# A change to a kernel

A Trainium2 kernel in raw Bass. Each change is traced through the code before it is run; then its result is given, and at the end why.

## The inputs

From the reference program:

~~~python
kernel_name = 'mk_audio_tower_d1_tok_audfeat1024_r4_bd32a4'
~~~

The reference program's inputs, by name, type and shape:

~~~text
x: float32 [16, 375, 256]
L0_tok_W: float32 [512, 256]
L0_tok_b: float32 [256]
L0_ffn_sim_matrix: float32 [256, 8]
L0_ffn_gates: float32 [8]
L0_ffn_q_proj: float32 [8, 256, 128]
L0_ffn_k_proj: float32 [8, 256, 128]
L0_ffn_v_proj: float32 [8, 256, 128]
L0_ffn_o_proj: float32 [8, 128, 256]
~~~

## The kernel

This version passes the check below. Parts that the changes do not touch are left out, as marked.

~~~python
import math
from contextlib import ExitStack
import concourse.bass as bass
from concourse import mybir
P = 128
ALU = mybir.AluOpType
ACT = mybir.ActivationFunctionType
F32 = mybir.dt.float32
F16 = mybir.dt.float16
AX_X = mybir.AxisListType.X
X_SCALE = 2.0 ** 6
LN_SCALE = 2.0 ** 11
W_SCALE = 2.0 ** 8
Q_SCALE = 2.0 ** 4
P_SCALE = 2.0 ** 13
LN_EPS = 1e-5
COS_EPS = 1e-8
NORM_EPS = 1e-12
MASKED = -1e30
def audio_tower_kernel(nc, x, tok_w, tok_b, sim_matrix, gates, q_proj, k_proj, v_proj, o_proj, out):
    B, T1, C = x.shape
    T = T1 - 1
    E, _, D = q_proj.shape
    NT = -(-T // P)
    TP = NT * P
    LAST = T - (NT - 1) * P
    NC = C // P
    PAIRS = NT * E // 2
    KEYS = [min((i + 1) * P, T) for i in range(NT)]
    S_OFF = [P * i * (i + 1) // 2 for i in range(NT)]
    PT_OFF = [sum(TP - P * jj for jj in range(j)) for j in range(NT)]
    PW = S_OFF[-1] + TP
    SCORE_SCALE = 1.0 / (Q_SCALE * Q_SCALE * math.sqrt(D))
    LOG_P = math.log(P_SCALE)
    with ExitStack() as ctx:
        def sb(name, shape, dt=F32):
            return ctx.enter_context(nc.sbuf_tensor(name, shape, dt))
        def sem(name):
            return ctx.enter_context(nc.semaphore(name))
# ... lines 40 to 55 left out
        def part(region, start, *dims):
            flat = region[:, start:start + math.prod(dims)]
            names = "abcd"[:len(dims)]
            sizes = {k: n for k, n in zip(names[1:], dims[1:])}
            return flat.rearrange(f"p ({' '.join(names)}) -> p {' '.join(names)}", **sizes)
# ... lines 61 to 65 left out
        moments = [sb(f"moments{n}", [P, NT, 2]) for n in (1, 2)]
        small = [sb(f"small{n}", [P, 6, NT]) for n in (1, 2)]
        xs = [part(region_b, n * NT * C, NT, C) for n in (0, 1)]
        xhl = [sb(f"xhl{n}", [P, 2, NT, C], F16) for n in (1, 2)]
        xT = [sb(f"xT{n}", [P, 2, NC, TP], F16) for n in (1, 2)]
        rnorm_row = sb("rnorm_row", [P, TP])
        inv_norms = part(region_a, 0, NT, TP)
        cosine = part(region_a, NT * TP, NT, T)
        exp1 = part(region_a, 2 * NT * TP, NT, T)
# ... lines 75 to 90 left out
        kT = sb("kT", [P, 2, TP], F16)
        vT = sb("vT", [P, 2, TP], F16)
        v_tok = sb("v_tok", [P, 2, NT, D], F16)
        scores = region_a[:, 3 * NT * TP:3 * NT * TP + PW]
# ... lines 95 to 107 left out
        stage_tok = part(region_b, E * C, 2, NC, C)
        stage_sim = sb("stage_sim", [P, 4, NC, E])
        sim_norm = sb("sim_norm", [P, 4, E])
        gate_tmp = sb("gate_tmp", [P, 3, E])
        read_x = sb("read_x", [B, C])
        read_xT = sb("read_xT", [P, NC, B])
        read_bias = sb("read_bias", [B, C])
        read_row = sb("read_row", [B, C])
        d_read = nc.dram_tensor("d_read", [B * C], F32, kind="Internal").ap()
        d_rnorm = nc.dram_tensor("d_rnorm", [B, TP], F32, kind="Internal").ap()
        d_mask = nc.dram_tensor("d_mask", [B, E * TP], F16, kind="Internal").ap()
        bank = [ctx.enter_context(nc.psum_tensor(f"bank{i}", [P, 512], F32)) for i in range(8)]
        qkv_bank = [bank[0], bank[1], bank[0]]
        out_bank = [bank[2], bank[3]]
        work = [bank[4], bank[5]]
        turn = [bank[6], bank[7]]
        def as16(b, n):
            return b[:, 0:n // 2].bitcast(F16)
        s_w_loaded = sem("w_loaded")
        s_wo_loaded = sem("wo_loaded")
        s_tok_loaded = sem("tok_loaded")
        s_small_loaded = sem("small_loaded")
        s_read_stored = sem("read_stored")
        s_read_loaded = sem("read_loaded")
        s_consts = sem("consts")
# ... lines 133 to 158 left out
        s_rn_stored = sem("rn_stored")
        s_rn_loaded = sem("rn_loaded")
        s_invn_ready = sem("invn_ready")
        s_dots_done = sem("dots_done")
        s_cos_ready = sem("cos_ready")
        s_exp1_full = sem("exp1_full")
        s_exp1_hi = sem("exp1_hi")
# ... lines 166 to 196 left out
        s_k_done = sem("k_done")
        s_v_done = sem("v_done")
        s_q_hi = sem("q_hi")
        s_q_lo = sem("q_lo")
        s_k_hi = sem("k_hi")
        s_k_lo = sem("k_lo")
        s_v_hi = sem("v_hi")
        s_v_lo = sem("v_lo")
        s_v_turned = sem("v_turned")
# ... lines 206 to 228 left out
        s_dve_passed = sem("dve_passed")
        s_sp_passed = sem("sp_passed")
        LOADS = 2
        N_SMALL = 16 * 5
        def tok_batches(loop_engine, body):
            body(0, 0, False)
            body(1, 1, False)
            with loop_engine.Fori(2, B - 3, 2) as i:
                body(i, 0, False)
                body(i + 1, 1, False)
            body(B - 2, 0, False)
            body(B - 1, 1, True)
        def pipeline(loop_engine, step):
            step(-1, 0, None, None, None)
            step(0, 1, 0, None, None)
            step(1, 2, 1, 0, None)
            step(2, 3, 2, 1, 0)
            with loop_engine.Fori(3, B - 1) as i:
                step(i, i + 1, i, i - 1, i - 2)
            step(B - 1, None, B - 1, B - 2, B - 3)
            step(B, None, None, B - 1, B - 2)
            step(B + 1, None, None, None, B - 1)
        RP = 8
        def later(b):
            return not isinstance(b, int) or b > 0
        block = ctx.enter_context(nc.Block())
        @block.sync
        def _(sp):
            def load(b, par, waits):
                if waits:
                    sp.wait_ge(s_in_turned, (b - 1) * NC).then_inc(s_sp_passed, 1)
                sem_in = s_x_loaded1 if par else s_x_loaded0
                sp.dma_start(xin[:, par, 0:NT - 1, :],
                             x[b, 1:1 + (NT - 1) * P, :].rearrange("(t p) c -> p t c", p=P)).then_inc(sem_in, 16)
                sp.dma_start(xin[0:LAST, par, NT - 1, :], x[b, 1 + (NT - 1) * P:T1, :]).then_inc(sem_in, 16)
# ... lines 264 to 281 left out
            def store(n, t):
                sp.wait_ge(s_pair_added, n * NT * E + (t + 1) * E).then_inc(s_sp_passed, 1)
                rows = P if t < NT - 1 else LAST
                sp.dma_start(out[n, t * P:t * P + rows, :], h[0:rows, n, t, :]).then_inc(s_stored, 16)
            def step(i, g, f, m, n):
                if g is not None:
                    sp.wait_ge(s_rnorm1, g + 1).then_inc(s_sp_passed, 1)
                    sp.dma_start(d_rnorm[g, :].rearrange("(p t) -> p t", p=P), small[0][:, 5, :]).then_inc(s_rn_stored, 16)
                    sp.wait_ge(s_rn_stored, 16 * (g + 1)).then_inc(s_sp_passed, 1)
                    if later(g):
                        sp.wait_ge(s_invn_ready, NT * g).then_inc(s_sp_passed, 1)
                    sp.dma_start(rnorm_row[:, :], d_rnorm[g, :].partition_broadcast(P)).then_inc(s_rn_loaded, 16)
                if f is not None:
                    sp.wait_ge(s_mask_row, f + 1).then_inc(s_sp_passed, 1)
                    sp.dma_start(d_mask[f, :].rearrange("(e t) -> e t", e=E), maskT[:, :]).then_inc(s_mask_stored, 16)
                    sp.wait_ge(s_mask_stored, 16 * (f + 1)).then_inc(s_sp_passed, 1)
                    if later(f):
                        sp.wait_ge(s_xm_ready, E * f).then_inc(s_sp_passed, 1)
                    sp.dma_start(mask_all[:, :, :].rearrange("p e t -> p (e t)"),
                                 d_mask[f, :].partition_broadcast(P)).then_inc(s_mask_loaded, 16)
                if n is not None:
                    for t in range(NT):
                        store(n, t)
# ... lines 305 to 307 left out
        def _(pool):
# ... lines 309 to 319 left out
            g.memset(causal[:, :], 0.0)
            for b in (qT, kT, vT, aoT):
                g.memset(b[:, :, :], 0.0)
            g.memset(exp2_hl[:, :, :], 0.0)
# ... lines 324 to 331 left out
            g.tensor_tensor(sim_norm[:, 1, :], sim_norm[:, 0, :],
                            p_half[:, 0:1].broadcast_to([P, E]), ALU.pow).then_inc(s_setup_pool, 1)
            def norm_rows(n, b, scale, floor):
                sm, v, chain = small[n], moments[n][:, :, 1], (s_pool1, s_pool2)[n]
                per = 5
                pool.wait_ge((s_moments1, s_moments2)[n], NT * (b + 1)).then_inc(s_pool_passed, 1)
                g.tensor_scalar(sm[:, 0, :], v, LN_EPS, None, ALU.add).then_inc(chain, 1)
                pool.wait_ge(chain, per * b + 1).then_inc(s_pool_passed, 1)
                g.tensor_tensor(sm[:, 1, :], sm[:, 0, :], m_half[:, :], ALU.pow).then_inc(chain, 1)
                pool.wait_ge(chain, per * b + 2).then_inc(s_pool_passed, 1)
                g.tensor_scalar(sm[:, 4, :], sm[:, 1, :], LN_SCALE, None, ALU.mult).then_inc((s_scale1, s_scale2)[n], 1)
                g.tensor_tensor(sm[:, 2, :], v, sm[:, 1, :], ALU.mult).then_inc(chain, 1)
                pool.wait_ge(chain, per * b + 3).then_inc(s_pool_passed, 1)
                g.tensor_tensor(sm[:, 3, :], sm[:, 2, :], sm[:, 1, :], ALU.mult).then_inc(chain, 1)
                pool.wait_ge(chain, per * b + 4).then_inc(s_pool_passed, 1)
                g.tensor_scalar(sm[:, 2, :], sm[:, 3, :], C * scale, floor * scale, ALU.mult, ALU.max).then_inc(chain, 1)
                pool.wait_ge(chain, per * b + 5).then_inc(s_pool_passed, 1)
                if n == 0 and later(b):
                    pool.wait_ge(s_rn_stored, 16 * b).then_inc(s_pool_passed, 1)
                    pool.wait_ge(s_invn_ready, NT * b).then_inc(s_pool_passed, 1)
                g.tensor_tensor(sm[:, 5, :], sm[:, 2, :], m_half[:, :], ALU.pow).then_inc((s_rnorm1, s_rnorm2)[n], 1)
            def low_1(b):
                pool.wait_ge(s_hi1, b + 1).then_inc(s_pool_passed, 1)
                if later(b):
                    pool.wait_ge(s_att_done, NT * b).then_inc(s_pool_passed, 1)
                g.tensor_tensor(xhl[0][:, 1, :, :], xs[0][:, :, :], xhl[0][:, 0, :, :],
                                ALU.subtract).then_inc(s_lo1, 1)
            def route_weights(b):
                at = [0]
                per = 6
                def after(ins):
                    ins.then_inc(s_weigh_pool, 1)
                    at[0] += 1
                    pool.wait_ge(s_weigh_pool, per * b + at[0]).then_inc(s_pool_passed, 1)
                mask = lg[:, 8, :, :]
                pool.wait_ge(s_mask_ready, 2 * (b + 1)).then_inc(s_pool_passed, 1)
                after(g.tensor_tensor(lg[:, 9, :, :], lg[:, 4, :, :], mask, ALU.mult))
                after(g.tensor_scalar(lg[:, 7, :, :], mask, -1.0, 1e9, ALU.add, ALU.mult))
                after(g.tensor_tensor(lg[:, 9, :, :], lg[:, 9, :, :], lg[:, 7, :, :], ALU.add))
                pool.wait_ge(s_weigh_dve, 3 * b + 1).then_inc(s_pool_passed, 1)
                after(g.tensor_tensor(lg[:, 6, :, :], lg[:, 9, :, :],
                                      row3[:, 2, :].unsqueeze(2).broadcast_to([P, NT, E]), ALU.subtract))
                pool.wait_ge(s_weigh_dve, 3 * b + 3).then_inc(s_pool_passed, 1)
                after(g.tensor_tensor(lg[:, 9, :, :], lg[:, 7, :, :],
                                      row3[:, 4, :].unsqueeze(2).broadcast_to([P, NT, E]), ALU.mult))
                after(g.tensor_tensor(route_w[:, b, :, :], lg[:, 9, :, :], mask, ALU.mult))
                assert at[0] == per
            def step(i, g1, f, m, n):
                if f is not None:
                    if later(f):
                        pool.wait_ge(s_h2_ready, NT * f).then_inc(s_pool_passed, 1)
                    g.tensor_scalar(hx_scaled[:, :, :], xs[0][:, :, :], 1.0 / LN_SCALE, None, ALU.mult).then_inc(s_hx_s, 1)
                    pool.wait_ge(s_hx_s, f + 1).then_inc(s_pool_passed, 1)
                    g.tensor_tensor(hx[:, :, :], hx_scaled[:, :, :], h[:, f, :, :], ALU.add).then_inc(s_hx_ready, 1)
                    for t in range(NT):
                        pool.wait_ge(s_exp1_hi, NT * f + t + 1).then_inc(s_pool_passed, 1)
                        g.tensor_tensor(exp1_hl[:, 1, t, 0:T], exp1[:, t, :], exp1_hl[:, 0, t, 0:T],
                                        ALU.subtract).then_inc(s_exp1_lo, 1)
                if g1 is not None:
                    norm_rows(0, g1, 1.0, 1e-38)
                if n is not None:
                    pool.wait_ge(s_exp2_hi, NT * (n + 1)).then_inc(s_pool_passed, 1)
                    if later(n):
                        pool.wait_ge(s_pT_lo_turned, n).then_inc(s_pool_passed, 1)
                    for i in range(NT):
                        sl = slice(S_OFF[i], S_OFF[i] + KEYS[i])
                        last = g.tensor_tensor(exp2_hl[:, 1, sl], exp2[:, sl], exp2_hl[:, 0, sl], ALU.subtract)
                    last.then_inc(s_exp2_lo, 1)
                if f is not None:
                    norm_rows(1, f, LN_SCALE ** 4, NORM_EPS * NORM_EPS)
                if g1 is not None:
                    low_1(g1)
                if f is not None:
                    route_weights(f)
            pool.wait_ge(s_h_ready, B).then_inc(s_pool_passed, 1)
            pool.wait_ge(s_setup_dve, 9).then_inc(s_pool_passed, 1)
            pipeline(pool, step)
        @block.scalar
        def _(act):
            a = nc.scalar
            for n, w in enumerate((q_proj, k_proj, v_proj)):
                for c in range(NC):
                    act.dma_start(stage_qkv[:, n, c, :, :],
                                  w[:, c * P:(c + 1) * P, :].rearrange("e p d -> p e d")).then_inc(s_w_loaded, 16)
            act.dma_start(stage_o[:, :].rearrange("p (e c) -> p e c", e=E),
                          o_proj.rearrange("e d c -> d e c")).then_inc(s_wo_loaded, 16)
            act.wait_ge(s_tok_loaded, 16)
            a.activation(w_tok[:, 0, :, :], stage_tok[:, 0, :, :], ACT.Copy, scale=W_SCALE).then_inc(s_wsplit_hi, 1)
            def split_in(b, par):
                for c in range(NC):
                    act.wait_ge(s_in_turned, NC * b + c + 1)
                    if c == 0 and (not isinstance(b, int) or b >= 2):
                        act.wait_ge(s_tok_done, b - 1)
                    a.activation(xinT[:, par, 0, c, :], turn[c][:, 0:TP], ACT.Copy, scale=X_SCALE).then_inc(s_in_hi, 1)
            def gelu(b, par):
                act.wait_ge(s_pre_ready, 2 * (b + 1))
                a.activation(h[:, b, 0:NT - 1, :], pre[:, par, 0:NT - 1, :], ACT.Gelu)
                a.activation(h[0:LAST, b, NT - 1, :], pre[0:LAST, par, NT - 1, :], ACT.Gelu).then_inc(s_h_ready, 1)
            def body(b, par, last):
                if not last:
                    split_in(b + 1, 1 - par)
                gelu(b, par)
# ... lines 434 to 445 left out
            a.activation(gate_tmp[:, 1, :], gate_tmp[:, 0, :], ACT.Exp, scale=-1.0).then_inc(s_wsplit_hi, 1)
            def high(n, b):
                act.wait_ge((s_xs1, s_xs2)[n], NT * (b + 1))
                if later(b):
                    act.wait_ge((s_att_done, s_turned2_hi)[n], (NT, 1)[n] * b)
                a.activation(xhl[n][:, 0, :, :], xs[n][:, :, :], ACT.Copy).then_inc((s_hi1, s_hi2)[n], 1)
            def head_high(dst, src, done, count, ready, waits, scale):
                act.wait_ge(done, count)
                for q, v in waits:
                    act.wait_ge(q, v)
                a.activation(dst[:, 0, 0:T], src[:, 0:T], ACT.Copy, scale=scale).then_inc(ready, 1)
            qkv_out = 1.0 / (LN_SCALE * W_SCALE) * Q_SCALE
            def step(i, g1, f, m, n):
                if n is not None:
                    head_high(vT, qkv_bank[2], s_v_done, E * (n + 1), s_v_hi,
                              [(s_v_turned, n)] if later(n) else [], qkv_out)
                if f is not None:
                    act.wait_ge(s_turned1_hi, f + 1)
                    if later(f):
                        act.wait_ge(s_dots_done, NT * f)
                    a.activation(xT[0][:, 0, :, :].rearrange("p c t -> p (c t)"), as16(turn[0], NC * TP),
                                 ACT.Copy).then_inc(s_T1_hi, 1)
                    for t in range(NT):
                        act.wait_ge(s_cos_ready, NT * f + t + 1)
                        if t == 0 and later(f):
                            act.wait_ge(s_exp1_lo, NT * f)
                            act.wait_ge(s_att_done, NT * f)
                            act.wait_ge(s_sum1_s, f)
# ... lines 474 to 478 left out
                if n is not None:
# ... lines 480 to 496 left out
                    a.activation(pT[:, 0, :], as16(turn[1], PW), ACT.Copy).then_inc(s_pT_hi, 1)
                    head_high(aoT, out_bank[1], s_pv_done, n + 1, s_ao_hi,
                              [(s_pair_done, PAIRS * n)] if later(n) else [], 1.0 / (P_SCALE * Q_SCALE))
                if f is not None:
                    high(1, f)
                if m is not None:
                    head_high(qT, qkv_bank[0], s_q_done, m + 1, s_q_hi,
                              [(s_scores_done, NT * m)] if later(m) else [], qkv_out)
                if f is not None:
                    act.wait_ge(s_turned2_hi, f + 1)
                    if later(f):
                        act.wait_ge(s_xm_ready, E * f)
                    a.activation(xT[1][:, 0, :, :].rearrange("p c t -> p (c t)"), as16(turn[0], NC * TP),
                                 ACT.Copy).then_inc(s_T2_hi, 1)
                if g1 is not None:
                    high(0, g1)
                if f is not None:
                    act.wait_ge(s_mask_turned, f + 1)
                    if later(f):
                        act.wait_ge(s_mask_stored, 16 * f)
                    a.activation(maskT[:, :], as16(turn[1], TP)[0:E, :], ACT.Copy).then_inc(s_mask_row, 1)
                    act.wait_ge(s_weigh_pool, 6 * f + 4)
                    a.activation(lg[:, 7, :, :], lg[:, 6, :, :], ACT.Exp).then_inc(s_route_exp, 1)
                if m is not None:
                    head_high(kT, qkv_bank[1], s_k_done, m + 1, s_k_hi,
                              [(s_scores_done, NT * m)] if later(m) else [], qkv_out)
            act.wait_ge(s_consts, 2)
            pipeline(act, step)
        @block.vector
        def _(dve):
            v = nc.vector
            v.memset(xin[96:P, :, NT - 1, :], 0.0).then_inc(s_zeroed, 1)
            v.memset(h[96:P, :, NT - 1, :], 0.0).then_inc(s_zeroed, 1)
            dve.wait_ge(s_wsplit_hi, 1)
            v.scalar_tensor_tensor(w_tok[:, 1, :, :].rearrange("p c n -> p (c n)"),
                                   stage_tok[:, 0, :, :].rearrange("p c n -> p (c n)"), W_SCALE,
                                   w_tok[:, 0, :, :].rearrange("p c n -> p (c n)"),
                                   ALU.mult, ALU.subtract).then_inc(s_wsplit_lo, 1)
            dve.wait_ge(s_setup_pe, 1)
            v.tensor_copy(read_xT[:, :, :].rearrange("p c b -> p (c b)"), bank[2][:, 0:NC * B]).then_inc(s_setup_dve, 1)
            dve.wait_ge(s_small_loaded, N_SMALL)
            v.tensor_tensor(stage_sim[:, 1, :, :], stage_sim[:, 0, :, :], stage_sim[:, 0, :, :],
                            ALU.mult).then_inc(s_setup_dve, 1)
            dve.wait_ge(s_setup_pe, 2)
            v.tensor_tensor(read_row[:, :], bank[2][0:B, 0:C], read_bias[:, :], ALU.add).then_inc(s_setup_dve, 1)
            dve.wait_ge(s_setup_pe, 3)
            v.memset(gate_tmp[:, 2, :], 1.0).then_inc(s_setup_dve, 1)
            v.tensor_copy(sim_norm[:, 0, :], bank[3][:, 0:E]).then_inc(s_setup_dve, 1)
            def split_low(b, par):
                for c in range(NC):
                    dve.wait_ge(s_in_hi, NC * b + c + 1)
                    v.scalar_tensor_tensor(xinT[:, par, 1, c, :], turn[c][:, 0:TP], X_SCALE, xinT[:, par, 0, c, :],
                                           ALU.mult, ALU.subtract).then_inc(s_in_lo, 1)
            def add_read(b, par):
                dve.wait_ge(s_tok_done, b + 1)
                if not isinstance(b, int) or b >= 2:
                    dve.wait_ge(s_h_ready, b - 1)
                for lo, n, src in ((0, NT - 1, tok_bank[par][0]), (NT - 1, 1, tok_bank[par][1])):
                    v.scalar_tensor_tensor(
                        pre[:, par, lo:lo + n, :], src[:, 0:n * C].rearrange("p (t c) -> p t c", t=n),
                        1.0 / (X_SCALE * W_SCALE), read_add[:, b, :].unsqueeze(1).broadcast_to([P, n, C]),
                        ALU.mult, ALU.add).then_inc(s_pre_ready, 1)
            tok_bank = [[bank[0], bank[1]], [bank[4], bank[5]]]
            def body(b, par, last):
                if not last:
                    split_low(b + 1, 1 - par)
                add_read(b, par)
# ... lines 564 to 567 left out
            v.tensor_scalar(sim_norm[:, 2, :], sim_norm[:, 1, :], NORM_EPS, 1.0 / LN_SCALE, ALU.max,
                            ALU.mult).then_inc(s_setup_dve, 1)
            dve.wait_ge(s_setup_dve, 6)
            v.reciprocal(sim_norm[:, 3, :], sim_norm[:, 2, :]).then_inc(s_routed_dve, 1)
            dve.wait_ge(s_routed_dve, 1)
            v.tensor_tensor(stage_sim[:, 3, :, :], stage_sim[:, 0, :, :],
                            sim_norm[:, 3, :].unsqueeze(1).broadcast_to([P, NC, E]), ALU.mult).then_inc(s_setup_dve, 1)
            for n in range(3):
                dve.wait_ge(s_wsplit_hi, n + 2)
                v.scalar_tensor_tensor(w_qkv[:, 1, n, :, :, :].rearrange("p c e d -> p (c e d)"),
                                       stage_qkv[:, n, :, :, :].rearrange("p c e d -> p (c e d)"), W_SCALE,
                                       w_qkv[:, 0, n, :, :, :].rearrange("p c e d -> p (c e d)"),
                                       ALU.mult, ALU.subtract).then_inc(s_wsplit_lo, 1)
            dve.wait_ge(s_wsplit_hi, 5)
            v.scalar_tensor_tensor(w_o[:, 1, :], stage_o[:, :], W_SCALE, w_o[:, 0, :],
                                   ALU.mult, ALU.subtract).then_inc(s_wsplit_lo, 1)
            dve.wait_ge(s_wsplit_hi, 6)
            v.tensor_tensor(w_sim[:, :, 1, :], stage_sim[:, 3, :, :], w_sim[:, :, 0, :],
# ... lines 586 to 590 left out
            def norm_stats(n, b):
                st, mo = (s_stats1, s_stats2)[n], (s_moments1, s_moments2)[n]
                for t in range(NT):
                    v.bn_stats(stats[n][:, t, :], h[:, b, t, :]).then_inc(st, 1)
                for t in range(NT):
                    dve.wait_ge(st, NT * b + t + 1).then_inc(s_dve_passed, 1)
                    v.bn_aggr(moments[n][:, t, :], stats[n][:, t, :]).then_inc(mo, 1)
            def norm_apply(n, b):
                dve.wait_ge((s_scale1, s_scale2)[n], b + 1)
                if later(b):
                    dve.wait_ge((s_lo1, s_lo2)[n], b)
                if n == 0 and later(b):
                    dve.wait_ge(s_hx_ready, b).then_inc(s_dve_passed, 1)
                for t in range(NT):
                    v.tensor_scalar(xs[n][:, t, :], h[:, b, t, :], moments[n][:, t, 0:1], small[n][:, 4, t:t + 1],
                                    ALU.subtract, ALU.mult).then_inc((s_xs1, s_xs2)[n], 1)
            def head_low(dst, src, hi, count, ready, scale):
                dve.wait_ge(hi, count)
                v.scalar_tensor_tensor(dst[:, 1, 0:T], src[:, 0:T], scale, dst[:, 0, 0:T],
                                       ALU.mult, ALU.subtract).then_inc(ready, 1)
            qkv_out = 1.0 / (LN_SCALE * W_SCALE) * Q_SCALE
            def add_pair(n, p):
                t, e0 = p // (E // 2), 2 * (p % (E // 2))
                dve.wait_ge(s_pair_done, PAIRS * n + p + 1)
                for k in range(2):
                    if k or e0:
                        dve.wait_ge(s_pair_added, NT * E * n + 2 * p + k)
                    v.scalar_tensor_tensor(h[:, n, t, :], out_bank[p % 2][:, k * C:(k + 1) * C],
                                           out_w[:, t, e0 + k:e0 + k + 1], h[:, n, t, :],
                                           ALU.mult, ALU.add).then_inc(s_pair_added, 1)
            def route(b):
                at = [0]
                def after(ins):
                    ins.then_inc(s_route_dve, 1)
                    at[0] += 1
                    dve.wait_ge(s_route_dve, RP * b + at[0])
                L, M = lg[:, 2, :, :], lg[:, 3, :, :]
# ... lines 628 to 636 left out
                after(v.tensor_tensor(lg[:, 1, :, :], lg[:, 0, :, :],
                                      small[1][:, 5, :].unsqueeze(2).broadcast_to([P, NT, E]), ALU.mult))
                if later(b):
                    dve.wait_ge(s_weigh_pool, 6 * b)
# ... lines 641 to 646 left out
                after(v.tensor_tensor(cmp[:, 2, :, :], cmp[:, 1, :, :],
                                      lower[:, :, :].rearrange("p a b -> p (a b)").unsqueeze(1).broadcast_to([P, NT, E * E]),
                                      ALU.mult))
                v.tensor_scalar(row3[:, 1, :], row3[:, 0, :], 0.0, None, ALU.is_equal)
                after(v.tensor_tensor(cmp[:, 3, :, :], cmp[:, 2, :, :], cmp[:, 0, :, :], ALU.add))
                after(v.tensor_reduce(lg[:, 5, :, :].rearrange("p t e -> p (t e)"),
                                      cmp[:, 3, :, :].rearrange("p t (a b) -> p (t a) b", a=E), AX_X, ALU.add))
                after(v.scalar_tensor_tensor(lg[:, 0, :, :], lg[:, 5, :, :], 2.0,
                                             row3[:, 1, :].unsqueeze(2).broadcast_to([P, NT, E]),
                                             ALU.is_lt, ALU.mult))
                if later(b):
                    dve.wait_ge(s_mask_turned, b)
# ... lines 659 to 661 left out
            def mask_tokens(b, e):
                if e == 0:
                    dve.wait_ge(s_mask_loaded, 16 * (b + 1))
                    dve.wait_ge(s_T2_hi, b + 1)
                    dve.wait_ge(s_T2_lo, b + 1)
                if later(b):
                    dve.wait_ge(s_v_done, E * (b - 1) + e + 1)
                v.tensor_tensor(xm[:, e, :, 0:T], xT[1][:, :, :, 0:T].rearrange("p a c t -> p (a c) t"),
                                mask_all[:, e, 0:T].unsqueeze(1).broadcast_to([P, 2 * NC, T]),
                                ALU.mult).then_inc(s_xm_ready, 1)
            def step(i, g1, f, m, n):
                def pairs(a, b):
                    if n is not None:
                        for p in range(a, b):
                            add_pair(n, p)
                if n is not None:
                    head_low(vT, qkv_bank[2], s_v_hi, n + 1, s_v_lo, qkv_out)
                if f is not None:
                    dve.wait_ge(s_turned1_lo, f + 1)
                    v.tensor_copy(xT[0][:, 1, :, :].rearrange("p c t -> p (c t)"),
                                  as16(turn[1], NC * TP)).then_inc(s_T1_lo, 1)
                    dve.wait_ge(s_rn_loaded, 16 * (f + 1)).then_inc(s_dve_passed, 1)
                    for t in range(NT):
                        v.tensor_scalar(inv_norms[:, t, :].rearrange("p (a b) -> p a b", a=NT),
                                        rnorm_row[:, :].rearrange("p (b a) -> p a b", a=NT), small[0][:, 5, t:t + 1],
                                        1.0 / COS_EPS, ALU.mult, ALU.min).then_inc(s_invn_ready, 1)
                    for t in range(NT):
                        dve.wait_ge(s_invn_ready, NT * f + t + 1)
                        dve.wait_ge(s_dots_done, NT * f + t + 1)
                        if t == 0 and later(f):
                            dve.wait_ge(s_exp1_hi, NT * f)
                        v.tensor_tensor(cosine[:, t, :], work[t % 2][:, 0:T], inv_norms[:, t, 0:T],
                                        ALU.mult).then_inc(s_cos_ready, 1)
                if n is not None:
                    for i in range(NT):
                        dve.wait_ge(s_scores_done, NT * n + i + 1).then_inc(s_dve_passed, 1)
                        if i == 0 and later(n):
                            dve.wait_ge(s_exp2_hi, NT * n).then_inc(s_dve_passed, 1)
                            dve.wait_ge(s_negmax_ready, n).then_inc(s_dve_passed, 1)
                        v.tensor_tensor_reduce(scores[:, S_OFF[i]:S_OFF[i] + KEYS[i]], out_bank[i % 2][:, 0:KEYS[i]],
                                               causal[:, TP - P - i * P:TP - P - i * P + KEYS[i]], 1.0, -3e38,
                                               ALU.add, ALU.max, row_max[:, i:i + 1]).then_inc(s_scores_out, 1)
                if g1 is not None:
                    norm_stats(0, g1)
                if n is not None:
                    dve.wait_ge(s_v_turned, n + 1)
                    if later(n):
                        dve.wait_ge(s_pv_done, n)
                    v.tensor_copy(v_tok[:, :, :, :].rearrange("p a t d -> p (a t d)"),
                                  as16(turn[0], 2 * NT * D)).then_inc(s_v_tok_ready, 1)
                if f is not None:
                    dve.wait_ge(s_exp1_full, NT * (f + 1))
                    v.tensor_scalar(sum1_scaled[:, :], sum1[:, :], LN_SCALE, None, ALU.mult).then_inc(s_sum1_s, 1)
                    dve.wait_ge(s_sum1_s, f + 1)
                    v.reciprocal(inv_sum1[:, :], sum1_scaled[:, :]).then_inc(s_sum1_i, 1)
                    dve.wait_ge(s_sum1_i, f + 1).then_inc(s_dve_passed, 1)
                    dve.wait_ge(s_hx_ready, f + 1).then_inc(s_dve_passed, 1)
                    for t in range(NT):
                        dve.wait_ge(s_att_done, NT * f + t + 1)
                        v.scalar_tensor_tensor(h[:, f, t, :], work[(t + 1) % 2][:, 0:C], inv_sum1[:, t:t + 1],
                                               hx[:, t, :], ALU.mult, ALU.add).then_inc(s_h2_ready, 1)
                    dve.wait_ge(s_h2_ready, NT * (f + 1)).then_inc(s_dve_passed, 1)
                    norm_stats(1, f)
                if g1 is not None:
                    norm_apply(0, g1)
                if n is not None:
                    dve.wait_ge(s_pT_lo_turned, n + 1)
                    v.tensor_copy(pT[:, 1, :], as16(turn[0], PW)).then_inc(s_pT_lo, 1)
                if f is not None:
                    norm_apply(1, f)
                if n is not None:
                    head_low(aoT, out_bank[1], s_ao_hi, n + 1, s_ao_lo, 1.0 / (P_SCALE * Q_SCALE))
                    v.tensor_scalar(sum2_scaled[:, :], sum2[:, :], W_SCALE / P_SCALE, None,
                                    ALU.mult).then_inc(s_sum2_s, 1)
                if f is not None:
                    dve.wait_ge(s_hi2, f + 1)
                    if later(f):
# ... lines 739 to 741 left out
                if n is not None:
# ... lines 743 to 745 left out
                    v.tensor_tensor(out_w[:, :, :], route_w[:, n, :, :],
                                    inv_sum2[:, :].unsqueeze(2).broadcast_to([P, NT, E]),
                                    ALU.mult).then_inc(s_out_w_ready, 1)
                    dve.wait_ge(s_out_w_ready, n + 1)
                if m is not None:
                    head_low(qT, qkv_bank[0], s_q_hi, m + 1, s_q_lo, qkv_out)
                if f is not None:
                    dve.wait_ge(s_turned2_lo, f + 1)
# ... lines 754 to 756 left out
                if f is not None:
                    route(f)
                pairs(1, 3)
                if f is not None:
                    dve.wait_ge(s_weigh_pool, 6 * f + 3)
                    v.tensor_reduce(row3[:, 2, :], lg[:, 9, :, :], AX_X, ALU.max).then_inc(s_weigh_dve, 1)
                pairs(3, 4)
                if f is not None:
                    dve.wait_ge(s_route_exp, f + 1)
                    v.tensor_reduce(row3[:, 3, :], lg[:, 7, :, :], AX_X, ALU.add).then_inc(s_weigh_dve, 1)
                    dve.wait_ge(s_weigh_dve, 3 * f + 2)
                    v.reciprocal(row3[:, 4, :], row3[:, 3, :]).then_inc(s_weigh_dve, 1)
                pairs(4, 5)
                if m is not None:
                    head_low(kT, qkv_bank[1], s_k_hi, m + 1, s_k_lo, qkv_out)
                pairs(5, 6)
                for e in range(E):
                    if e < 6:
                        pairs(6 + e, 7 + e)
                    if f is not None:
                        mask_tokens(f, e)
            dve.wait_ge(s_h_ready, B)
            dve.wait_ge(s_consts, 2)
            pipeline(dve, step)
        @block.tensor
        def _(pe):
            t_ = nc.tensor
            tok_bank = [[bank[0], bank[1]], [bank[4], bank[5]]]
            pe.wait_ge(s_consts, 1)
            pe.wait_ge(s_small_loaded, N_SMALL)
            for c in range(NC):
                last = t_.transpose(bank[2][:, c * B:(c + 1) * B], read_x[:, c * P:(c + 1) * P], ident[0:B, 0:B])
            last.then_inc(s_setup_pe, 1)
            pe.wait_ge(s_tok_loaded, 16)
            pe.wait_ge(s_setup_dve, 1)
            for c in range(NC):
                last = t_.matmul(bank[2][0:B, 0:C], read_xT[:, c, :], stage_tok[:, 1, c, :],
                                 start=(c == 0), stop=(c == NC - 1))
            last.then_inc(s_setup_pe, 1)
            pe.wait_ge(s_setup_dve, 2)
            pe.wait_ge(s_consts, 2)
            for c in range(NC):
                last = t_.matmul(bank[3][:, 0:E], ones[:, :], stage_sim[:, 1, c, :], start=(c == 0), stop=(c == NC - 1))
            last.then_inc(s_setup_pe, 1)
            def turn_in(b, par):
                pe.wait_ge(s_x_loaded1 if par else s_x_loaded0, 16 * LOADS * (b // 2 + 1) if isinstance(b, int)
                           else (b + (2 - par)) * (8 * LOADS))
                for c in range(NC):
                    if later(b):
                        pe.wait_ge(s_in_lo, NC * (b - 1) + c + 1)
                    for t in range(NT):
                        last = t_.transpose(turn[c][:, t * P:(t + 1) * P], xin[:, par, t, c * P:(c + 1) * P], ident[:, :])
                    last.then_inc(s_in_turned, 1)
# ... lines 810 to 822 left out
            def body(b, par, last):
                if not last:
                    turn_in(b + 1, 1 - par)
                project(b, par)
# ... lines 827 to 829 left out
            def turn_rows(n, b, part, dst, done):
                for c in range(NC):
                    for t in range(NT):
                        last = t_.transpose(as16(dst, NC * TP)[:, c * TP + t * P:c * TP + (t + 1) * P],
                                            xhl[n][:, part, t, c * P:(c + 1) * P], ident16[:, :])
                last.then_inc(done, 1)
            def split_product(dst, left, right, starts, stops, done=None):
                k = 0
                for lp, rp in ((0, 0), (0, 1), (1, 0)):
                    last = t_.matmul(dst, left[lp], right[rp], start=(starts and k == 0), stop=(stops and k == 2),
                                     skip_group_check=True)
                    k += 1
                if done is not None:
                    last.then_inc(done, 1)
            def unit(m, which, e):
                done = (s_q_done, s_k_done, s_v_done)[which]
                if which == 0:
                    pe.wait_ge(s_xm_ready, E * m + e + 1)
                if e == 0:
                    if which == 0 and later(m):
                        pe.wait_ge(s_v_lo, m)
                    if which == 1 and later(m):
                        pe.wait_ge(s_k_lo, m)
                    if which == 2:
                        pe.wait_ge(s_q_lo, m + 1)
                dst = qkv_bank[which][:, 0:T]
                for c in range(NC):
                    split_product(dst, [w_qkv[:, p, which, c, e, :] for p in range(2)],
                                  [xm[:, e, p * NC + c, 0:T] for p in range(2)],
                                  e == 0 and c == 0, e == E - 1 and c == NC - 1,
                                  done if (e == E - 1 or which == 2) and c == NC - 1 else None)
            def dots(f, t):
                if t == 0:
                    pe.wait_ge(s_T1_hi, f + 1)
                    pe.wait_ge(s_T1_lo, f + 1)
                    if later(f):
                        pe.wait_ge(s_h2_ready, NT * f)
                if t == 2:
                    pe.wait_ge(s_cos_ready, NT * f + 1)
                for c in range(NC):
                    split_product(work[t % 2][:, 0:T], [xT[0][:, p, c, t * P:(t + 1) * P] for p in range(2)],
                                  [xT[0][:, p, c, 0:T] for p in range(2)], c == 0, c == NC - 1,
                                  s_dots_done if c == NC - 1 else None)
            def attend(f, t):
                if t == 0:
                    pe.wait_ge(s_exp1_lo, NT * (f + 1))
                    pe.wait_ge(s_cos_ready, NT * (f + 1))
                if t == 2:
                    pe.wait_ge(s_h2_ready, NT * f + 1)
                for j in range(NT):
                    split_product(work[(t + 1) % 2][:, 0:C], [exp1_hl[:, p, j, t * P:(t + 1) * P] for p in range(2)],
                                  [xhl[0][:, p, j, :] for p in range(2)], j == 0, j == NT - 1,
                                  s_att_done if j == NT - 1 else None)
            def logits(f):
                pe.wait_ge(s_T2_hi, f + 1)
                pe.wait_ge(s_T2_lo, f + 1)
                for t in range(NT):
                    dst = turn[0][:, t * 2 * E:(t + 1) * 2 * E]
                    for c in range(NC):
                        t_.matmul(dst, xT[1][:, 0, c, t * P:(t + 1) * P], w_sim[:, c, :, :].rearrange("p a e -> p (a e)"),
                                  start=(c == 0), stop=False, skip_group_check=True)
                    for c in range(NC):
                        last = t_.matmul(dst[:, 0:E], xT[1][:, 1, c, t * P:(t + 1) * P], w_sim[:, c, 0, :],
                                         start=False, stop=(c == NC - 1), skip_group_check=True)
                last.then_inc(s_logits_done, 1)
            def turn_mask(f):
                pe.wait_ge(s_mask_ready, 2 * (f + 1))
                pe.wait_ge(s_T2_lo, f + 1)
                for t in range(NT):
                    last = t_.transpose(as16(turn[1], TP)[0:E, t * P:(t + 1) * P], mask16[:, t, :], ident16[:, :])
                last.then_inc(s_mask_turned, 1)
            def score(n, i):
                if i == 0:
                    pe.wait_ge(s_q_lo, n + 1)
                    pe.wait_ge(s_k_lo, n + 1)
                    if later(n):
                        pe.wait_ge(s_pair_added, NT * E * n)
                if i == 2:
                    pe.wait_ge(s_scores_out, NT * n + 1)
                split_product(out_bank[i % 2][:, 0:KEYS[i]], [qT[:, p, i * P:(i + 1) * P] for p in range(2)],
                              [kT[:, p, 0:KEYS[i]] for p in range(2)], True, True, s_scores_done)
            def turn_v(n):
                pe.wait_ge(s_v_hi, n + 1)
                pe.wait_ge(s_v_lo, n + 1)
                for p in range(2):
                    for t in range(NT):
                        last = t_.transpose(as16(turn[0], 2 * NT * D)[:, (p * NT + t) * D:(p * NT + t + 1) * D],
                                            vT[:, p, t * P:(t + 1) * P], ident16[:, :])
                last.then_inc(s_v_turned, 1)
            def turn_probs(n):
                pe.wait_ge(s_exp2_hi, NT * (n + 1))
                pe.wait_ge(s_exp2_lo, n + 1)
                pe.wait_ge(s_v_tok_ready, n + 1)
                for p, dst, done in ((0, turn[1], s_pT_hi_turned), (1, turn[0], s_pT_lo_turned)):
                    for i in range(NT):
                        for j in range(i + 1):
                            at = PT_OFF[j] + (i - j) * P
                            last = t_.transpose(as16(dst, PW)[:, at:at + P],
                                                exp2_hl[:, p, S_OFF[i] + j * P:S_OFF[i] + (j + 1) * P], ident16[:, :])
                    last.then_inc(done, 1)
            def probs_v(n):
                pe.wait_ge(s_pT_hi, n + 1)
                pe.wait_ge(s_pT_lo, n + 1)
                for j in range(NT):
                    nq = T - j * P
                    split_product(out_bank[1][:, j * P:T], [v_tok[:, p, j, :] for p in range(2)],
                                  [pT[:, p, PT_OFF[j]:PT_OFF[j] + nq] for p in range(2)], j == 0, j == NT - 1,
                                  s_pv_done if j == NT - 1 else None)
            def pair(n, p):
                t, q = p // (E // 2), p % (E // 2)
                if p == 0:
                    pe.wait_ge(s_ao_hi, n + 1)
                    pe.wait_ge(s_ao_lo, n + 1)
                if p >= 2:
                    pe.wait_ge(s_pair_added, NT * E * n + 2 * (p - 1))
                elif later(n):
                    pe.wait_ge(s_pair_added, NT * E * n - 2 * (1 - p))
                split_product(out_bank[p % 2][:, :], [aoT[:, k, t * P:(t + 1) * P] for k in range(2)],
                              [w_o[:, k, 2 * q * C:(2 * q + 2) * C] for k in range(2)], True, True, s_pair_done)
            def step(i, g1, f, m, n):
                def F(fn, *a):
                    if f is not None:
                        fn(f, *a)
                def M(*us):
                    if m is not None:
                        for u in us:
                            unit(m, u // E, u % E)
                def N(fn, *a):
                    if n is not None:
                        fn(n, *a)
                if f is not None:
                    pe.wait_ge(s_hi1, f + 1)
                    if later(f):
                        pe.wait_ge(s_logits_out, f)
                        pe.wait_ge(s_mask_row, f)
                    turn_rows(0, f, 0, turn[0], s_turned1_hi)
                    pe.wait_ge(s_lo1, f + 1)
                    turn_rows(0, f, 1, turn[1], s_turned1_lo)
                M(0)
                F(dots, 0)
                F(dots, 1)
                M(1)
                F(dots, 2)
                N(score, 0)
                N(score, 1)
                M(2, 3)
                N(score, 2)
                if f is not None:
                    pe.wait_ge(s_T1_hi, f + 1)
                elif n == B - 2:
                    pe.wait_ge(s_logits_out, B)
                    pe.wait_ge(s_mask_row, B)
                N(turn_v)
# ... lines 983 to 1017 left out
_INS = ['x', 'L0_tok_W', 'L0_tok_b', 'L0_ffn_sim_matrix', 'L0_ffn_gates', 'L0_ffn_q_proj', 'L0_ffn_k_proj',
        'L0_ffn_v_proj', 'L0_ffn_o_proj']
def kernel(**inputs):
# ... lines 1021 to 1026 left out
    for name in _INS:
        a = _np.ascontiguousarray(inputs[name])
        arrays[f"in_{name}_dram"] = a
        args.append(nc.dram_tensor(f"in_{name}_dram", a.shape, _mybir.dt.from_np(a.dtype), kind="ExternalInput").ap())
    B, T1, C = inputs['x'].shape
    args.append(nc.dram_tensor("out_0_dram", (B, T1 - 1, C), _mybir.dt.from_np(_np.dtype('float32')),
# ... lines 1033 to 1037 left out
~~~

## The check

Each version is built for the chip and then run in the instruction-level simulator with its race detector on. The run must end, and the outputs must be finite and agree with the reference within bounds. A version can fail by a data race, a semaphore race, a deadlock, NaN or inf, wrong values, a read of memory that it has not written, or a refusal by the build. The simulator fills memory that was never written with NaN and refuses most reads of bytes that still belong to an earlier tile.

## Change 1, to the kernel above

~~~diff
--- before.py
+++ after.py
@@ -117,7 +117,7 @@
         d_rnorm = nc.dram_tensor("d_rnorm", [B, TP], F32, kind="Internal").ap()
         d_mask = nc.dram_tensor("d_mask", [B, E * TP], F16, kind="Internal").ap()
         bank = [ctx.enter_context(nc.psum_tensor(f"bank{i}", [P, 512], F32)) for i in range(8)]
-        qkv_bank = [bank[0], bank[1], bank[0]]
+        qkv_bank = [bank[0], bank[1], bank[5]]
         out_bank = [bank[2], bank[3]]
         work = [bank[4], bank[5]]
         turn = [bank[6], bank[7]]
@@ -387,8 +387,6 @@
                         pool.wait_ge(s_exp1_hi, NT * f + t + 1).then_inc(s_pool_passed, 1)
                         g.tensor_tensor(exp1_hl[:, 1, t, 0:T], exp1[:, t, :], exp1_hl[:, 0, t, 0:T],
                                         ALU.subtract).then_inc(s_exp1_lo, 1)
-                if g1 is not None:
-                    norm_rows(0, g1, 1.0, 1e-38)
                 if n is not None:
                     pool.wait_ge(s_exp2_hi, NT * (n + 1)).then_inc(s_pool_passed, 1)
                     if later(n):
@@ -400,9 +398,11 @@
                 if f is not None:
                     norm_rows(1, f, LN_SCALE ** 4, NORM_EPS * NORM_EPS)
                 if g1 is not None:
+                    norm_rows(0, g1, 1.0, 1e-38)
+                if f is not None:
+                    route_weights(f)
+                if g1 is not None:
                     low_1(g1)
-                if f is not None:
-                    route_weights(f)
             pool.wait_ge(s_h_ready, B).then_inc(s_pool_passed, 1)
             pool.wait_ge(s_setup_dve, 9).then_inc(s_pool_passed, 1)
             pipeline(pool, step)
@@ -456,9 +456,6 @@
                 a.activation(dst[:, 0, 0:T], src[:, 0:T], ACT.Copy, scale=scale).then_inc(ready, 1)
             qkv_out = 1.0 / (LN_SCALE * W_SCALE) * Q_SCALE
             def step(i, g1, f, m, n):
-                if n is not None:
-                    head_high(vT, qkv_bank[2], s_v_done, E * (n + 1), s_v_hi,
-                              [(s_v_turned, n)] if later(n) else [], qkv_out)
                 if f is not None:
                     act.wait_ge(s_turned1_hi, f + 1)
                     if later(f):
@@ -508,8 +505,6 @@
                         act.wait_ge(s_xm_ready, E * f)
                     a.activation(xT[1][:, 0, :, :].rearrange("p c t -> p (c t)"), as16(turn[0], NC * TP),
                                  ACT.Copy).then_inc(s_T2_hi, 1)
-                if g1 is not None:
-                    high(0, g1)
                 if f is not None:
                     act.wait_ge(s_mask_turned, f + 1)
                     if later(f):
@@ -517,9 +512,13 @@
                     a.activation(maskT[:, :], as16(turn[1], TP)[0:E, :], ACT.Copy).then_inc(s_mask_row, 1)
                     act.wait_ge(s_weigh_pool, 6 * f + 4)
                     a.activation(lg[:, 7, :, :], lg[:, 6, :, :], ACT.Exp).then_inc(s_route_exp, 1)
+                if g1 is not None:
+                    high(0, g1)
                 if m is not None:
                     head_high(kT, qkv_bank[1], s_k_done, m + 1, s_k_hi,
                               [(s_scores_done, NT * m)] if later(m) else [], qkv_out)
+                    head_high(vT, qkv_bank[2], s_v_done, E * (m + 1), s_v_hi,
+                              [(s_v_turned, m)] if later(m) else [], qkv_out)
             act.wait_ge(s_consts, 2)
             pipeline(act, step)
         @block.vector
@@ -674,17 +673,10 @@
                     if n is not None:
                         for p in range(a, b):
                             add_pair(n, p)
-                if n is not None:
-                    head_low(vT, qkv_bank[2], s_v_hi, n + 1, s_v_lo, qkv_out)
                 if f is not None:
                     dve.wait_ge(s_turned1_lo, f + 1)
                     v.tensor_copy(xT[0][:, 1, :, :].rearrange("p c t -> p (c t)"),
                                   as16(turn[1], NC * TP)).then_inc(s_T1_lo, 1)
-                    dve.wait_ge(s_rn_loaded, 16 * (f + 1)).then_inc(s_dve_passed, 1)
-                    for t in range(NT):
-                        v.tensor_scalar(inv_norms[:, t, :].rearrange("p (a b) -> p a b", a=NT),
-                                        rnorm_row[:, :].rearrange("p (b a) -> p a b", a=NT), small[0][:, 5, t:t + 1],
-                                        1.0 / COS_EPS, ALU.mult, ALU.min).then_inc(s_invn_ready, 1)
                     for t in range(NT):
                         dve.wait_ge(s_invn_ready, NT * f + t + 1)
                         dve.wait_ge(s_dots_done, NT * f + t + 1)
@@ -722,8 +714,6 @@
                                                hx[:, t, :], ALU.mult, ALU.add).then_inc(s_h2_ready, 1)
                     dve.wait_ge(s_h2_ready, NT * (f + 1)).then_inc(s_dve_passed, 1)
                     norm_stats(1, f)
-                if g1 is not None:
-                    norm_apply(0, g1)
                 if n is not None:
                     dve.wait_ge(s_pT_lo_turned, n + 1)
                     v.tensor_copy(pT[:, 1, :], as16(turn[0], PW)).then_inc(s_pT_lo, 1)
@@ -766,15 +756,27 @@
                     v.tensor_reduce(row3[:, 3, :], lg[:, 7, :, :], AX_X, ALU.add).then_inc(s_weigh_dve, 1)
                     dve.wait_ge(s_weigh_dve, 3 * f + 2)
                     v.reciprocal(row3[:, 4, :], row3[:, 3, :]).then_inc(s_weigh_dve, 1)
+                if g1 is not None:
+                    norm_apply(0, g1)
                 pairs(4, 5)
                 if m is not None:
                     head_low(kT, qkv_bank[1], s_k_hi, m + 1, s_k_lo, qkv_out)
+                if g1 is not None:
+                    dve.wait_ge(s_rn_loaded, 16 * (g1 + 1)).then_inc(s_dve_passed, 1)
+                    if later(g1):
+                        dve.wait_ge(s_cos_ready, NT * g1).then_inc(s_dve_passed, 1)
+                    for t in range(NT):
+                        v.tensor_scalar(inv_norms[:, t, :].rearrange("p (a b) -> p a b", a=NT),
+                                        rnorm_row[:, :].rearrange("p (b a) -> p a b", a=NT), small[0][:, 5, t:t + 1],
+                                        1.0 / COS_EPS, ALU.mult, ALU.min).then_inc(s_invn_ready, 1)
                 pairs(5, 6)
                 for e in range(E):
                     if e < 6:
                         pairs(6 + e, 7 + e)
                     if f is not None:
                         mask_tokens(f, e)
+                    if e == E - 2 and m is not None:
+                        head_low(vT, qkv_bank[2], s_v_hi, m + 1, s_v_lo, qkv_out)
             dve.wait_ge(s_h_ready, B)
             dve.wait_ge(s_consts, 2)
             pipeline(dve, step)
@@ -847,18 +849,20 @@
                     pe.wait_ge(s_xm_ready, E * m + e + 1)
                 if e == 0:
                     if which == 0 and later(m):
-                        pe.wait_ge(s_v_lo, m)
+                        pe.wait_ge(s_q_lo, m)
                     if which == 1 and later(m):
                         pe.wait_ge(s_k_lo, m)
-                    if which == 2:
-                        pe.wait_ge(s_q_lo, m + 1)
+                    if which == 2 and later(m):
+                        pe.wait_ge(s_v_lo, m)
                 dst = qkv_bank[which][:, 0:T]
                 for c in range(NC):
                     split_product(dst, [w_qkv[:, p, which, c, e, :] for p in range(2)],
                                   [xm[:, e, p * NC + c, 0:T] for p in range(2)],
                                   e == 0 and c == 0, e == E - 1 and c == NC - 1,
                                   done if (e == E - 1 or which == 2) and c == NC - 1 else None)
-            def dots(f, t):
+            def dots(f, t, m=None):
+                if t == 1 and m is not None and later(m):
+                    pe.wait_ge(s_v_lo, m)
                 if t == 0:
                     pe.wait_ge(s_T1_hi, f + 1)
                     pe.wait_ge(s_T1_lo, f + 1)
@@ -967,7 +971,7 @@
                     turn_rows(0, f, 1, turn[1], s_turned1_lo)
                 M(0)
                 F(dots, 0)
-                F(dots, 1)
+                F(dots, 1, m)
                 M(1)
                 F(dots, 2)
                 N(score, 0)
~~~

### Trace

**Step 1. Inventory, in diff order.**
- `qkv_bank[2]`: bank[0] becomes bank[5], which is also `work[1]`.
- Pool `step`: `norm_rows(0, g1)` moves behind `norm_rows(1, f)`, and `low_1(g1)` moves behind `route_weights(f)` (small[0], xhl[0], s_scale1, s_rnorm1, s_lo1).
- Scalar `step`: the vT head moves from image n at the start to image m at the end, and `high(0, g1)` moves behind the route Exp (s_v_hi, s_hi1).
- Vector `step`: `inv_norms` moves from f at the start to g1 near the end, with a new wait on s_cos_ready. `norm_apply(0, g1)` moves behind the routing sums. `head_low(vT)` moves to e == E-2 with m.
- PE `unit`: Q waits `s_q_lo >= m` and V waits `s_v_lo >= m`; V's `s_q_lo, m + 1` is gone.
- PE `dots`: new parameter m, and a wait on s_v_lo at t == 1.

**Step 2. Sizes.** `if i == 2` in `score` and twelve pairs (`pairs(6 + e, 7 + e)` for e < 6) fit NT = 3 and E = 8. Units are thus 0-7 for Q, 8-15 for K and 16-23 for V. An interior step i holds g1 = i+1, f = i, m = i-1, n = i-2.

**Step 3. Bank 5, V against the next dots.** Can `dots(f, 1)` overwrite V before evacuation? In step 2, m = 1 and `pe.wait_ge(s_v_lo, m)` asks for 1, which is V of image 0, evacuated by the vector engine in step 1. In step i the wait asks for i-1, that is images 0..i-2. `head_low` itself follows `dve.wait_ge(hi, count)`, so the scalar read is covered too. In step 1, m = 0 and no V has been produced. In step B, f is None, so no dots run. The wait precedes the bank-5 write in every trip.

**Step 4. Bank 5, dots and attend against V.** `attend` uses `work[(t + 1) % 2]`, so t = 0 and t = 2 write bank 5. V unit 16 clears that bank's bits by its start flag; the Trainium skill's PSUM page says a first matmul clears the bits of the whole 2 KiB bank. V also overwrites the columns that attend wrote there, so it must come after attend t = 2 and after the vector read of it.

The calls of M(16..23) lie in the omitted part of `step`. Their order relative to attend can still be derived from the passing code. There V waited `s_q_lo, m + 1`, whose vector `head_low(qT)` stands after `dve.wait_ge(s_h2_ready, NT * (f + 1))` in the same step, and that needs all three attends. Had V stood before attend on PE, the old version would have hung. PE order is therefore attend, then V, and the diff does not move those calls.

Does a PE wait still cover the last vector read of `work[1]`? If `probs_v(n)` stands between, it waits on s_pT_lo, whose copy follows the h2 wait on the vector queue. If `turn_rows(1, f, ...)` stands between, its data come from s_hi2, then s_xs2, s_scale2 and s_moments2, each after h2. `logits` waits on s_T2_lo, also later. Which of these precedes unit 16 is not printed. In step 1, n is None, so only the f chain serves. This remains a point that cannot be fully closed on the printed lines.

**Step 5. V against the prior V, and Q in bank 0.** V unit 0 waits `s_v_lo >= m`, images 0..m-1. Q in bank 0 waits `s_q_lo >= m`; V no longer shares the bank, so the old v_lo wait for Q is not needed. For m = 0 the setup use of bank 0 by `tok_bank` lies before xm_ready, which Q waits on. In step B, V has f None: attend of B-1 was read in step B-1, and xm_ready for B-1, produced after that read, was already waited on by Q.

**Step 6. vT reuse.** Step i writes vT for m while `turn_v(n)`, n = m-1, reads the earlier one. The scalar wait `(s_v_turned, m)` equals n+1, so both halves have been turned. `head_low` follows s_v_hi and inherits this. `turn_v(n)` waits on v_hi and v_lo n+1, met in the step before. Image B-1 is evacuated in step B, where the e loop still runs with m set, and turned in step B+1. Image 0 is evacuated in step 1.

**Step 7. Can the end of the step hang?** At e == 6 the vector engine waits on `s_v_hi`, needing v_done 8(m+1). Do V units wait on anything later? Their only own wait is the earlier image's v_lo. All twelve pairs are added by e = 5, so PE's pair waits are met. Scalar reaches vT after kT and `high(0, g1)`; the latter needs xs1, which vector writes before `pairs(4, 5)` and before its own kT wait. That leaves no circle. `mask_tokens(f, 7)` waits on v_done for unit 7, already met.

**Step 8. inv_norms a step earlier.** Vector waits `s_rn_loaded, 16 * (g1 + 1)`. The sync queue loads it after s_rnorm1 and `s_invn_ready, NT * g`, the latter met in the preceding step. Pool's `norm_rows(0, g1)` waits for moments1 (issued earlier on vector), `s_rn_stored, 16 * b` and `s_invn_ready, NT * b`, also from the preceding step. It stands before `route_weights`, so it does not wait on the routing. At g1 = 0 the later branches are skipped, and step -1 makes counts 1..3; step 0's cosine waits 1, 2, 3.

Overwrite of inv_norms: `s_cos_ready, NT * g1` equals all three cosine products of f. At g1 = 1 it asks for 3. small[0] row 5 is read here, and pool's next write is held by s_invn_ready. rnorm_row is held likewise. Whether another omitted view of region_a aliases its first NT*TP words is not printed.

**Step 9. norm_apply, high, low_1 moved.** `norm_apply(0, g1)` waits on s_scale1, `s_lo1, b` from the preceding step, and `s_hx_ready, b`, which is f+1 from the start of pool's current step. `high(0, g1)` waits s_att_done 3·g1, satisfied by this step's attends. Pool then runs `low_1` after `route_weights`, whose s_weigh_dve 3f+3 comes before `norm_apply` on vector. Next step's hx_scaled reads xs[0] behind `low_1`'s s_hi1 wait, itself after xs1. moments[0] is rewritten only after the earlier rn_loaded wait, which proves pool's reads ended.

**Step 10. PSUM sharing elsewhere.** Scalar reads bank 5 only after v_done 8; vector reads it after v_hi; PE returns only after v_lo. The skill's PSUM page calls for guarding by bank, and these three waits do so. The moved operands keep their engines: pool still touches SBUF only.

**Step 11. Weighing.** No printed line shows a fault. The riskiest new access is V in bank 5. Its far side closes at `pe.wait_ge(s_v_lo, m)` in `dots`; its near side rests on the attend-before-V order from step 4 plus an in-between wait in omitted lines. An unseen alias of region_a is a smaller risk. The forecast is a pass; should it fail, a race on bank 5 would be met first.

Verdict before the run: it passes the check (chance of passing: 87 in 100).

### Result

The version passed the check.

## Why change 1 passed

A near version deadlocked:

~~~text
DeadlockException: Deadlock detected!
simulate(): machine quiescent with 8 timeline(s) still parked — deadlock:
  Core 0: DVE waits for PL, PL waits for ACT, ACT waits for DVE.
  The program has branches, so an instruction said to be still to come may never run.
  Core 0: DVE is stuck at I-1304 (TensorReduce, kernel.py:752): weigh_pool (Sem109) is 0 and must be >= 3. PL I-342 (TensorTensor, kernel.py:368) would add 1, but comes 4 instructions after I-338, where PL is stuck; 29 more instructions would add to it.
[cut]
~~~

From that version to this one:

~~~diff
--- before.py
+++ after.py
@@ -400,7 +400,8 @@
                 if g1 is not None:
                     norm_rows(0, g1, 1.0, 1e-38)
+                if f is not None:
+                    route_weights(f)
+                if g1 is not None:
                     low_1(g1)
-                if f is not None:
-                    route_weights(f)
             pool.wait_ge(s_h_ready, B).then_inc(s_pool_passed, 1)
             pool.wait_ge(s_setup_dve, 9).then_inc(s_pool_passed, 1)
@@ -510,9 +511,8 @@
                         act.wait_ge(s_mask_stored, 16 * f)
                     a.activation(maskT[:, :], as16(turn[1], TP)[0:E, :], ACT.Copy).then_inc(s_mask_row, 1)
+                    act.wait_ge(s_weigh_pool, 6 * f + 4)
+                    a.activation(lg[:, 7, :, :], lg[:, 6, :, :], ACT.Exp).then_inc(s_route_exp, 1)
                 if g1 is not None:
                     high(0, g1)
-                if f is not None:
-                    act.wait_ge(s_weigh_pool, 6 * f + 4)
-                    a.activation(lg[:, 7, :, :], lg[:, 6, :, :], ACT.Exp).then_inc(s_route_exp, 1)
                 if m is not None:
                     head_high(kT, qkv_bank[1], s_k_done, m + 1, s_k_hi,
~~~

The place most easily broken is the tail of a step, because `norm_apply(0, g1)` now stands on the vector queue after `dve.wait_ge(s_weigh_pool, 6 * f + 3)` and `dve.wait_ge(s_route_exp, f + 1)`. Everything feeding those two waits must be issued before anything that needs xs[0] of g1. Two orders keep this right: Pool runs `route_weights(f)` before `low_1(g1)`, and Scalar runs the route Exp before `high(0, g1)`.

The near version had both reversed. DVE stopped at I-1304, weigh_pool 0 of 3, so f = 0 and g1 = 1. The count fits: with `pool.wait_ge(s_hi1, b + 1)` as I-338, the s_att_done wait, the subtract and the s_mask_ready wait follow, and the first `route_weights` multiply is I-342. So PL likely sat in `low_1`, ACT likely in `high(0, 1)` waiting for s_xs1 >= 6, and DVE makes s_xs1 only after its stalled wait.

With only Pool's order mended, DVE would wait on s_route_exp while ACT waited on s_xs1 (not run). The rule comes from the code: each queue stops at its first unmet wait, so no wait may stand before work that the awaited engine needs first.

On a chip. No chip run of this version is shown, and a pass in the simulator leaves that open.

The trace in hindsight. The forecast was right. Step 9 decided it: "Pool then runs `low_1` after `route_weights`", with s_weigh_dve 3f+3 made before `norm_apply`. That is the order the near version lacked. Step 7 closed the kT and vT end. Neither names the s_route_exp wait, though step 1 records that `high(0, g1)` moves behind the Exp; reaching 3f+3 implies that wait was passed.



Steps 4 and 8 rested on left-out lines: what holds V unit 16 behind the vector read of `work[1]`, and whether another view aliases inv_norms. The pass shows only that neither led to a report in the simulator.

To carry over. When a producer is moved later on one queue, list the waits it now stands behind and check, on every engine that consumes it, that the work feeding those waits is issued before the consumer's own wait.
